# State-space sequence mixer plus gated feed-forward with Hadamard-mixed weights

A Trainium2 kernel in raw Bass, and a series of changes to it. Each change is traced through the code, then its result is given.

The kernel first prepares weights. Up, gate and down matrices are scaled, mixed by `butterfly` stages, transposed in `T` units, multiplied in `H` units and stored as fp16 high and low parts, while `wi` and `wo` are split directly. Every compute engine but Pool walks the same `ORDER` list and skips the steps that are not its own; Pool scales `down_nat` and runs its butterfly stages in a separate sequence. Buffers are heavily shared: `wo_nat` lies over `nat` and `half`, `mixed` over `wo`, `down_mix` over `wd`, and raw input weights over `wug`, so semaphore counts and explicit drains decide when bytes may be reused. When `prepared` reaches 5, a loop over `NBLOCKS` token blocks follows `TIMELINE`, passing matmul results through a ring of four PSUM banks.

## The inputs

The reference program's inputs, by name, type and shape:

~~~text
L0_attn_u: float32 [2, 2048, 512]
L0_attn_in_proj_w: float32 [512, 2192]
L0_attn_conv_weight: float32 [4, 1024]
L0_attn_conv_bias: float32 [1024]
L0_attn_A_log: float32 [16]
L0_attn_dt_bias: float32 [16]
L0_attn_D_param: float32 [16]
L0_attn_norm_scale: float32 [1024]
L0_attn_out_proj_w: float32 [1024, 512]
L0_ffn_SU_ug: float32 [512]
L0_ffn_SU_dp: float32 [2048]
L0_ffn_Wscale_ug: float32 [4096]
L0_ffn_Wscale_dp: float32 [512]
L0_ffn_W_up: float32 [2048, 512]
L0_ffn_W_gate: float32 [2048, 512]
L0_ffn_W_down: float32 [512, 2048]
~~~

## The kernel

This version passes the check below. Parts that the changes do not touch are left out, as marked.

~~~python
import concourse.bass as bass
from concourse import mybir
from contextlib import ExitStack
F32 = mybir.dt.float32
F16 = mybir.dt.float16
BF16 = mybir.dt.bfloat16
I32 = mybir.dt.int32
AX_X = mybir.AxisListType.X
ALU = mybir.AluOpType
ACT = mybir.ActivationFunctionType
P = 128
BATCH, SEQ, DM = 2, 2048, 512
DI, NS, NH, HD, TAPS = 1024, 64, 16, 64, 4
DPROJ = 2 * DI + 2 * NS + NH
FF = 2048
TB = 256
NT = TB // P
NBLK = SEQ // TB
NBLOCKS = BATCH * NBLK
KD = DM // P
CX = DI // P
KF = FF // P
BC0 = 2 * DI
NBC = 2 * NS + NH
LN_EPS, RMS_EPS = 1e-5, 1e-6
LA_MIN = -1000.0
RSQRT_SEED = float(0x5F3759DF - (1 << 22) + (1 << 30))
PEAK = 2.0 ** 15
XN_SCALE = 2.0 ** 11
H_SCALE = PEAK / DM
Y_SCALE = PEAK / 1024
H_UNDO = 0.5 * H_SCALE / (PEAK * XN_SCALE) ** 2
WI_GROUPS = [((0, DI), 0), ((DI, DI), 2), ((BC0, 2 * NS), 4), ((BC0 + 2 * NS, NH), 5)]
TIMELINE = """
# ... lines 35 to 42 left out
F8 D6 dec10 z00
F9 D7 z01 dec11 vw10
F10 D8 int10 yt00 yt01
F11 D9 itr10 O0 st10 dq12 dq13
F12 D10 dec12 dec13 vw11 ln
F13 D11 int11 itr11 st11 ssq1
z10 F14 D12 z11
F15 D13 xt0 xt1 yt10 D14 yt11 D15 O1 fin
""".split()
PREPARATION = {-1: "sq0 ba0 bb0", 0: "nq0", 1: "nb0", 2: "nq1", 3: "nb1 nq2", 4: "nb2 nq3", 5: "nb3 nq4", 6: "nb4 nq5", 7: "nb5 ws",
               8: "dsq0 wi0", 9: "dsq1", 10: "dsq2 wi1", 11: "dsq3", 12: "wi2", 14: "wi3", 25: "dx2", 27: "dx3", 28: "pk",
               33: "wo0", 34: "wo1", 35: "wo2", 36: "wo3", 37: "wo4", 38: "wo5", 39: "wo6", 40: "wo7"}
RING_READER = {"bc": "dve", "xp": "act", "qk": "act", "cs": "act", "G": "dve", "vt": "act", "dec": "act",
               "int": "dve", "itr": "dve", "st": "dve", "z": "dve", "yt": "dve", "xt": "dve"}
BANKS = 4
def kind(step):
    return step.rstrip("0123456789")
def index(step):
    return [int(c) for c in step[len(kind(step)):]]
RING = [s for s in TIMELINE if kind(s) in RING_READER]
NR = len(RING)
NR_ACT = sum(RING_READER[kind(s)] == "act" for s in RING)
NR_DVE = NR - NR_ACT
def filled(step):
    return RING.index(step) + 1
def emptied(step):
    who = RING_READER[kind(step)]
    return sum(RING_READER[kind(s)] == who for s in RING[:RING.index(step) + 1])
def before(step):
    n = RING.index(step)
    if n >= BANKS:
        return RING[n - BANKS], 0
    return [s for m, s in enumerate(RING) if m % BANKS == n][-1], 1
def program(nc, u, in_w, conv_w, conv_b, a_log, dt_bias, d_param, norm_scale, out_w,
# ... lines 77 to 82 left out
    GR = FF // DM
    ctx = ExitStack()
    with ctx:
        def sem(name):
            return ctx.enter_context(nc.semaphore(name))
        def sb(name, shape, dt=F32):
            return ctx.enter_context(nc.sbuf_tensor(name, shape, dt))
        banks = [ctx.enter_context(nc.psum_tensor(f"bank{n}", [P, 512], F32)) for n in range(8)]
# ... lines 91 to 98 left out
        after = sb("after", [P, P])
        ones = sb("ones", [P, P])
        upto16 = sb("upto16", [P, P], F16)
        after16 = sb("after16", [P, P], F16)
        gate_scale = sb("gate_scale", [P, KF])
        scal = sb("scal", [P, 5])
        S_BC, S_DT, S_Z, S_Y, S_OUT = (scal[:, n:n + 1] for n in range(5))
        WS_UG, WS_DP, SU_UG, SU_DP, NORM, CONVW, CONVB = 0, 32, 36, 40, 56, 64, 96
        vec_loaded, bcast_loaded, wi_loaded, wo_loaded, wo_early = (sem(n) for n in ("vec_loaded", "bcast_loaded", "wi_loaded", "wo_loaded", "wo_early"))
        down_loaded = [sem("down_loaded0"), sem("down_loaded1")]
        consts_made, cols_filled, cols_ready = sem("consts_made"), sem("cols_filled"), sem("cols_ready")
        had_ready, negexp_ready = sem("had_ready"), sem("negexp_ready")
        nat_loaded, nat_squared, half_done, mixed_done, mixed_used = (sem(n) for n in ("nat_loaded", "nat_squared", "half_done", "mixed_done", "mixed_used"))
        wt_filled, wt_copied, hw_filled, hw_high, hw_stored = (sem(n) for n in ("wt_filled", "wt_copied", "hw_filled", "hw_high", "hw_stored"))
        piece_squared, piece_summed, norms_filled, norms_taken = (sem(n) for n in ("piece_squared", "piece_summed", "norms_filled", "norms_taken"))
        wi_scales, wi_high, wi_split, down_squared, down_scaled, down_mixed, down_rest = (sem(n) for n in ("wi_scales", "wi_high", "wi_split", "down_squared", "down_scaled", "down_mixed", "down_rest"))
        peaks_ready, peaks_turned, peaks_diag, peaks_filled, all_scales, wo_high = (sem(n) for n in ("peaks_ready", "peaks_turned", "peaks_diag", "peaks_filled", "all_scales", "wo_high"))
        prepared = sem("prepared")
        with ExitStack() as prep:
            def tmp(name, shape, dt=F32):
                return prep.enter_context(nc.sbuf_tensor(name, shape, dt))
            big = tmp("big", [P, 4 * FF])
            down_nat = big[:, :].rearrange("p (t k) -> p t k", t=4)
            pair = tmp("pair", [P, 2, 4, DM])
            wo_nat = pair[:, :, :, :].rearrange("p s t n -> p (s t) n")
            wo32 = wo[:, :, :, :].rearrange("p a s n -> p (a s n)").bitcast(F32).rearrange("p (s t n) -> p s t n", s=2, t=4)
            nat, half = pair[:, 0, :, :], pair[:, 1, :, :]
            mixed = [wo32[:, n, :, :] for n in range(2)]
            down_mix = wd[:, :, :, :].rearrange("p a s n -> p (a s n)").bitcast(F32).rearrange("p (t k) -> p t k", t=4)
            zx_nat = [[wug[:, a, s, FF:2 * FF].bitcast(F32) for s in range(2)] for a in range(KD)]
            bc_nat = tmp("bc_nat", [P, KD, NBC])
            wi_flat = wi[:, :, :, :].rearrange("p a s n -> p (a s n)")
            wo_first = wi_flat[:, 0:2 * CX * DM].bitcast(F32).rearrange("p (a n) -> p a n", a=CX)
# ... lines 132 to 150 left out
            UG_UNITS = 2 * GR * KD
            UNITS = UG_UNITS + KF
            def down_stage(stage):
                return (down_nat, down_mix) if stage % 2 == 0 else (down_mix, down_nat)
            def wi_src(a, col, w):
                if col >= BC0:
                    return bc_nat[:, a, col - BC0:col - BC0 + w]
                return zx_nat[a][col // DI][:, col % DI:col % DI + w]
            NORM_BLOCKS = [[(wo_first[:, a, :], cols[:, NORM + a:NORM + a + 1]) for a in range(CX)]]
            NORM_BLOCKS += [[(wi_src(a, c, w), 1.0) for a in range(KD)]
                            for c, w in [(c, 512) for c in range(0, BC0, 512)] + [(BC0, NBC)]]
            PIECE = [sum(len(b) for b in NORM_BLOCKS[:n]) for n in range(len(NORM_BLOCKS) + 1)]
            steps = {n: [] for n in range(-1, UNITS)}
            for n, what in PREPARATION.items():
                steps[n] += what.split()
            for g in range(1, 2 * GR):
                steps[max(4 * g - 6, -1)] += [f"sq{g}", f"ba{g}"]
                steps[max(4 * g - 5, 0)] += [f"bb{g}"]
            ORDER = steps[-1] + ["T0"]
            for n in range(UNITS):
                ORDER += ([f"T{n + 1}"] if n + 1 < UNITS else []) + [f"H{n}"] + steps[n]
            def parse(step):
                k = kind(step)
                return k, int(step[len(k):] or 0)
            block = ctx.enter_context(nc.Block())
            @block.sync
            def _(sp):
                def load_group(g):
                    sp.dma_start(nat, (up_v[g] if g < GR else gate_v[g - GR])).then_inc(nat_loaded, 16)
                for at, rows, src in ((WS_UG, 32, ws_ug), (WS_DP, 4, ws_dp), (SU_UG, 4, su_ug), (SU_DP, 16, su_dp), (NORM, 8, norm_scale), (CONVB, 8, conv_b)):
                    sp.dma_start(vec[at:at + rows, :], src.rearrange("(r p) -> r p", p=P)).then_inc(vec_loaded, 16)
                sp.dma_start(vec[CONVW:CONVW + 32, :], conv_w.rearrange("j (r p) -> (j r) p", p=P)).then_inc(vec_loaded, 16)
                for n, row in enumerate((dt_bias, a_log, d_param)):
                    sp.dma_start(brow[0:1, n * NH:(n + 1) * NH], row.rearrange("(a h) -> a h", a=1)).then_inc(bcast_loaded, 16)
                sp.dma_start(wo_first, out_w.rearrange("(a p) n -> p a n", p=P)).then_inc(wo_early, 16)
                for g in range(1, 2 * GR):
                    sp.wait_ge(nat_squared, g)
                    sp.wait_ge(half_done, g)
                    load_group(g)
                    if g == 1:
                        in_v = in_w.rearrange("(a p) n -> p a n", p=P)
                        for s in range(2):
                            sp.dma_start(wug[:, :, s, FF:2 * FF].bitcast(F32), in_v[:, :, s * DI:(s + 1) * DI]).then_inc(wi_loaded, 16)
                        sp.dma_start(bc_nat[:, :, :], in_v[:, :, BC0:DPROJ]).then_inc(wi_loaded, 16)
                    if g in (2, 3):
                        t = 2 * (g - 2)
                        sp.dma_start(down_nat[:, t:t + 2, :], down_v[:, t:t + 2, :]).then_inc(down_loaded[g - 2], 16)
                sp.wait_ge(nat_squared, 2 * GR)
                sp.wait_ge(mixed_done, 2 * GR)
                sp.dma_start(wo_nat, out_w.rearrange("(a p) n -> p a n", p=P)).then_inc(wo_loaded, 16)
                sp.sem_inc(prepared, 1)
            @block.gpsimd
            def _(pool):
                pool.memset(ones[:, :], 1.0)
                pool.memset(ones16[:, :], 1.0)
                pool.memset(ident[:, :], 0.0)
                pool.iota(hi0, [[0, P]], base=0, channel_multiplier=1)
                pool.iota(hi1, [[1, P]], base=0, channel_multiplier=0).then_inc(consts_made, 1)
                pool.wait_ge(consts_made, 1)
                pool.affine_select(out=ident[:, :], in_=ident[:, :], compare_op=ALU.not_equal, fill=1.0,
                                   base=0, pattern=[[-1, P]], channel_multiplier=1)
                pool.affine_select(out=upto[:, :], in_=ones[:, :], compare_op=ALU.is_ge, fill=0.0,
                                   base=0, pattern=[[1, P]], channel_multiplier=-1)
                pool.affine_select(out=after[:, :], in_=ones[:, :], compare_op=ALU.is_gt, fill=0.0,
                                   base=0, pattern=[[-1, P]], channel_multiplier=1).then_inc(consts_made, 1)
                pool.wait_ge(consts_made, 2)
                pool.tensor_copy(upto16[:, :], upto[:, :])
                pool.tensor_copy(after16[:, :], after[:, :]).then_inc(consts_made, 1)
                pool.wait_ge(cols_ready, 1)
                for t in range(KD):
                    pool.wait_ge(down_loaded[t // 2], 16)
                    pool.tensor_scalar(down_nat[:, t, :], down_nat[:, t, :], nat_scale[:, 32 + t:33 + t], None, ALU.mult).then_inc(down_scaled, 1)
                pool.wait_ge(down_scaled, KD)
                for stage in range(4):
                    if stage:
                        pool.wait_ge(down_mixed, stage)
                    if stage == 1:
                        pool.wait_ge(down_squared, KD)
                    a, b = down_stage(stage)
                    rows = slice(0, KD if stage < 2 else KD // 2)
                    va, vb = (x[:, rows, :].rearrange("p t (m c w) -> p (t m) c w", c=2, w=P << stage) for x in (a, b))
                    pool.tensor_tensor(vb[:, :, 0, :], va[:, :, 0, :], va[:, :, 1, :], ALU.add)
                    pool.tensor_tensor(vb[:, :, 1, :], va[:, :, 0, :], va[:, :, 1, :], ALU.subtract).then_inc(down_mixed, 1)
                pool.sem_inc(prepared, 1)
            @block.scalar
            def _(act):
                act.dma_start(nat, up_v[0]).then_inc(nat_loaded, 16)
                act.wait_ge(cols_filled, 1)
                nc.scalar.activation(cols[:, 0:104], banks[6][:, 0:104], ACT.Copy)
                nc.scalar.activation(row3[:, 0, :], banks[6][:, 128:128 + NH], ACT.Copy)
                nc.scalar.activation(row3[:, 1, :], banks[6][:, 128 + NH:128 + 2 * NH], ACT.Exp)
                nc.scalar.activation(row3[:, 2, :], banks[6][:, 128 + 2 * NH:128 + 3 * NH], ACT.Copy).then_inc(negexp_ready, 1)
                act.wait_ge(cols_ready, 1)
                for step in ORDER:
                    k, n = parse(step)
                    if k == "sq":
                        act.drain()
                        act.wait_ge(nat_loaded, 16 * (n + 1))
                        if n >= GR:
                            act.wait_ge(norms_taken, 6)
                        for t in range(4):
                            if n < GR:
                                dump = wug[:, t, 0, n * 512:(n + 1) * 512].bitcast(BF16)
                            else:
                                dump = banks[6 + t % 2][:, :]
                                if t == 2:
                                    act.drain()
                            ins = nc.scalar.activation(dump, nat[:, t, :], ACT.Square,
                                                       scale=cols[:, 4 * n + t:4 * n + t + 1], accum_out=nsq[:, 4 * n + t:4 * n + t + 1])
                        ins.then_inc(nat_squared, 1)
                    elif k == "nq":
                        if n == 0:
                            act.wait_ge(wo_early, 16)
                        if n == 1:
                            act.wait_ge(wi_loaded, 3 * 16)
                        for m, (src, scale) in enumerate(NORM_BLOCKS[n], PIECE[n]):
                            if m >= 8:
                                act.wait_ge(piece_summed, m - 7)
                            nc.scalar.activation(square[m % 8][:, 0:src.shape[-1]], src, ACT.Square, scale=scale).then_inc(piece_squared, 1)
                    elif k == "T":
                        act.wait_ge(wt_filled, n + 1)
                        if n >= 2:
                            act.wait_ge(hw_filled, n - 1)
                        nc.scalar.activation(wt[n % 2][:, :], banks[n % 2][:, :], ACT.Copy).then_inc(wt_copied, 1)
                    elif k == "H":
                        act.wait_ge(hw_filled, n + 1)
                        g, a = divmod(n, KD)
                        if n < UG_UNITS:
                            if n == GR * KD:
                                act.wait_ge(wi_split, 1)
                            dst, sc = wug[:, a, 0, g * 512:(g + 1) * 512], cols[:, SU_UG + a:SU_UG + a + 1]
                        else:
                            a = n - UG_UNITS
                            dst, sc = wd[:, a, 0, :], down_store[:, a:a + 1]
                        nc.scalar.activation(dst, banks[2 + n % 4][:, :], ACT.Copy, scale=sc).then_inc(hw_high, 1)
                    elif k == "wi":
                        act.wait_ge(wi_scales, 1)
                        for (c, w), s in WI_GROUPS:
                            ins = nc.scalar.activation(wi[:, n, 0, c:c + w], wi_src(n, c, w), ACT.Copy, scale=glob[:, s:s + 1])
                        ins.then_inc(wi_high, 1)
                    elif k == "dsq":
                        act.drain()
                        act.wait_ge(down_scaled, n + 1)
                        nc.scalar.activation(wi_flat[:, (KD - 1) * 2 * DPROJ:(KD - 1) * 2 * DPROJ + FF].bitcast(BF16), down_nat[:, n, :], ACT.Square,
                                             scale=float(FF) ** 0.5, accum_out=nsq[:, 32 + n:33 + n]).then_inc(down_squared, 1)
                    elif k == "pk":
                        act.wait_ge(all_scales, 1)
                    elif k == "wo":
                        act.wait_ge(wo_loaded, 16)
                        act.wait_ge(mixed_used, 2 * GR)
                        nc.scalar.activation(wo[:, n, 0, :], wo_nat[:, n, :], ACT.Copy, scale=wo_store[:, n:n + 1]).then_inc(wo_high, 1)
                act.drain().then_inc(prepared, 1)
            @block.vector
            def _(dve):
# ... lines 305 to 315 left out
                def power_above(sq, out):
                    s, o = sq.bitcast(I32), out.bitcast(I32)
                    nc.vector.tensor_scalar(o, s, 23, None, ALU.logical_shift_right)
                    dve.drain()
                    nc.vector.tensor_scalar(o, o, 129.0, None, ALU.add)
                    dve.drain()
                    nc.vector.tensor_scalar(o, o, 1, 23, ALU.logical_shift_right, ALU.logical_shift_left)
                    dve.drain()
                def inverse_power(x, out):
                    nc.vector.tensor_scalar(out.bitcast(I32), x.bitcast(I32), -1.0, float(254 << 23), ALU.mult, ALU.add)
                    dve.drain()
                def butterfly(src, dst, w):
                    vs = src.rearrange("p t (m c w) -> p (t m) c w", c=2, w=w)
                    vd = dst.rearrange("p t (m c w) -> p (t m) c w", c=2, w=w)
                    nc.vector.tensor_tensor(vd[:, :, 0, :], vs[:, :, 0, :], vs[:, :, 1, :], ALU.add)
                    return nc.vector.tensor_tensor(vd[:, :, 1, :], vs[:, :, 0, :], vs[:, :, 1, :], ALU.subtract)
                def peaks():
                    dve.wait_ge(down_squared, 4)
                    nc.vector.tensor_tensor(gu[:, :], pw[:, 0:KF], pw[:, KF:2 * KF], ALU.mult)
                    dve.drain()
                    nc.vector.reduce_max(peak[:, 0:1], gu[:, :], AX_X)
                    nc.vector.reduce_max(peak[:, 1:2], nsq[:, 32:36], AX_X).then_inc(peaks_ready, 1)
                    nc.vector.tensor_scalar(gate_scale[:, :], pw[:, KF:2 * KF], 0.5 * undo, None, ALU.mult)
                    dve.wait_ge(peaks_turned, 1)
                    nc.vector.reduce_max(peak2[:, 0:1], banks[6][0:2, 0:P], AX_X)
                    dve.drain()
                    nc.vector.tensor_scalar(peak2[:, 1:3], ident[0:2, 0:2], peak2[:, 0:1], None, ALU.mult).then_inc(peaks_diag, 1)
                    dve.wait_ge(peaks_filled, 1)
                    nc.vector.tensor_copy(glob[:, 8:10], banks[7][:, 0:2])
                    dve.drain()
                    power_above(glob[:, 9:10], glob[:, 9:10])
                    power_above(cmax[:, 6:7], cpw[:, 6:7])
                    nc.vector.tensor_tensor(glob[:, 10:11], glob[:, 8:9], glob[:, 9:10], ALU.mult)
                    nc.vector.tensor_tensor(glob[:, 11:12], cpw[:, 0:1], cpw[:, 6:7], ALU.mult)
                    dve.drain()
                    nc.vector.tensor_scalar(glob[:, 10:11], glob[:, 10:11], 1.0 / (H_SCALE * PEAK), None, ALU.mult)
                    nc.vector.tensor_scalar(glob[:, 11:12], glob[:, 11:12], 1.0 / (Y_SCALE * PEAK), None, ALU.mult)
                    dve.drain()
                    nc.vector.tensor_tensor(S_OUT, glob[:, 10:11], glob[:, 11:12], ALU.max)
                    dve.drain()
                    inverse_power(S_OUT, glob[:, 12:13])
                    inverse_power(cpw[:, 0:1], glob[:, 13:14])
                    nc.vector.tensor_scalar(glob[:, 14:15], glob[:, 12:13], 1.0 / H_SCALE, None, ALU.mult)
                    nc.vector.scalar_tensor_tensor(glob[:, 15:16], cpw[:, 0:1], 1.0 / Y_SCALE, glob[:, 12:13], ALU.mult, ALU.mult)
                    nc.vector.scalar_tensor_tensor(S_Y, glob[:, 13:14], Y_SCALE, S_Z, ALU.mult, ALU.mult)
                    dve.drain()
                    nc.vector.scalar_tensor_tensor(down_store[:, :], gu[:, :], glob[:, 14:15], cols[:, SU_DP:SU_DP + KF], ALU.mult, ALU.mult)
                    nc.vector.tensor_scalar(wo_store[:, :], cols[:, NORM:NORM + CX], glob[:, 15:16], None, ALU.mult).then_inc(all_scales, 1)
                    dve.wait_ge(all_scales, 1)
                undo = 1.0 / (PEAK * XN_SCALE)
                for step in ORDER:
                    k, n = parse(step)
                    if k == "ba":
                        dve.wait_ge(nat_loaded, 16 * (n + 1))
                        butterfly(nat, half, P).then_inc(half_done, 1)
                        if n == 0:
                            dve.wait_ge(negexp_ready, 1)
                            nc.vector.tensor_scalar(row3[:, 1, :], row3[:, 1, :], -1.0, None, ALU.mult)
                            nc.vector.tensor_scalar(conv[:, :], cols[:, CONVW:CONVW + (TAPS + 1) * CX], 0.5, None, ALU.mult)
                            nc.vector.tensor_scalar(nat_scale[:, 32:36], cols[:, WS_DP:WS_DP + 4], float(FF) ** -0.5, None, ALU.mult).then_inc(cols_ready, 1)
                    elif k == "bb":
                        dve.wait_ge(nat_squared, n + 1)
                        c = slice(4 * n, 4 * n + 4)
                        power_above(nsq[:, c], pw[:, c])
                        if n >= 2:
                            dve.wait_ge(mixed_used, n - 1)
                        butterfly(half, mixed[n % 2], 2 * P)
                        inverse_power(pw[:, c], nat_scale[:, c])
                        nc.vector.scalar_tensor_tensor(nat_scale[:, c], nat_scale[:, c], PEAK * float(DM) ** -0.5, cols[:, c], ALU.mult, ALU.mult)
                        dve.drain()
                        for t in range(4):
                            ins = nc.vector.tensor_scalar(mixed[n % 2][:, t, :], mixed[n % 2][:, t, :], nat_scale[:, 4 * n + t:4 * n + t + 1], None, ALU.mult)
                        ins.then_inc(mixed_done, 1)
                    elif k == "H":
                        dve.wait_ge(hw_high, n + 1)
                        g, a = divmod(n, KD)
                        if n < UG_UNITS:
                            dst, sc = wug[:, a, :, g * 512:(g + 1) * 512], cols[:, SU_UG + a:SU_UG + a + 1]
                        else:
                            a = n - UG_UNITS
                            dst, sc = wd[:, a, :, :], down_store[:, a:a + 1]
                        nc.vector.scalar_tensor_tensor(dst[:, 1, :], banks[2 + n % 4][:, :], sc, dst[:, 0, :], ALU.mult, ALU.subtract).then_inc(hw_stored, 1)
                    elif k == "nb":
                        dve.wait_ge(norms_filled, n + 1)
# ... lines 400 to 407 left out
                    elif k == "ws":
# ... lines 409 to 413 left out
                        inverse_power(cpw[:, 0:6], glob[:, 0:6])
                        nc.vector.tensor_scalar(glob[:, 0:6], glob[:, 0:6], PEAK, None, ALU.mult).then_inc(wi_scales, 1)
                        nc.vector.tensor_scalar(S_BC, cpw[:, 4:5], undo, None, ALU.mult)
                        nc.vector.tensor_scalar(S_DT, cpw[:, 5:6], undo, None, ALU.mult)
                        nc.vector.tensor_scalar(S_Z, cpw[:, 0:1], 0.5 * undo, None, ALU.mult)
                        nc.vector.tensor_scalar(glob[:, 6:7], cpw[:, 2:3], undo, None, ALU.mult)
                        dve.drain()
                        nc.vector.tensor_scalar(conv[:, 0:TAPS * CX], conv[:, 0:TAPS * CX], glob[:, 6:7], None, ALU.mult)
                    elif k == "wi":
                        dve.wait_ge(wi_high, n + 1)
                        for (c, w), s in WI_GROUPS:
                            ins = nc.vector.scalar_tensor_tensor(wi[:, n, 1, c:c + w], wi_src(n, c, w), glob[:, s:s + 1], wi[:, n, 0, c:c + w],
                                                                 ALU.mult, ALU.subtract)
                        if n == KD - 1:
                            ins.then_inc(wi_split, 1)
                            dve.wait_ge(wi_split, 1)
                    elif k == "dx":
                        dve.drain()
                        dve.wait_ge(down_mixed, 2)
                        a, b = down_stage(n)
                        butterfly(a[:, KD // 2:, :], b[:, KD // 2:, :], P << n).then_inc(down_rest, 1)
                    elif k == "pk":
                        peaks()
                    elif k == "wo":
                        dve.wait_ge(wo_high, n + 1)
                        nc.vector.scalar_tensor_tensor(wo[:, n, 1, :], wo_nat[:, n, :], wo_store[:, n:n + 1], wo[:, n, 0, :], ALU.mult, ALU.subtract)
                dve.drain().then_inc(prepared, 1)
            @block.tensor
            def _(pe):
                pe.wait_ge(consts_made, 2)
# ... lines 444 to 449 left out
                for step in ORDER:
# ... lines 451 to 461 left out
                    elif k == "T":
                        g, a = divmod(n, KD)
                        if n < UG_UNITS:
                            if a == 0:
                                pe.wait_ge(mixed_done, g + 1)
                            src = mixed[g % 2]
                        else:
                            a = n - UG_UNITS
                            pe.wait_ge(down_mixed, 4)
                            pe.wait_ge(down_rest, 2)
                            src = down_nat
                        if n >= 2:
                            pe.wait_ge(wt_copied, n - 1)
                        for t in range(4):
                            ins = nc.tensor.transpose(banks[n % 2][:, t * P:(t + 1) * P], src[:, t, a * P:(a + 1) * P], ident[:, :])
                        ins.then_inc(wt_filled, 1)
                        if n < UG_UNITS and a == KD - 1:
                            pe.wait_ge(wt_filled, n + 1)
                            pe.sem_inc(mixed_used, 1)
                    elif k == "H":
                        pe.wait_ge(wt_copied, n + 1)
# ... lines 483 to 485 left out
                    elif k == "pk":
                        pe.wait_ge(peaks_ready, 1)
                        pe.wait_ge(norms_taken, 6)
                        nc.tensor.transpose(banks[6][0:2, 0:P], peak[:, :], ident[:, :]).then_inc(peaks_turned, 1)
                        pe.wait_ge(peaks_diag, 1)
                        nc.tensor.matmul(banks[7][:, 0:2], ones[0:2, :], peak2[:, 1:3], start=True, stop=True).then_inc(peaks_filled, 1)
                pe.sem_inc(prepared, 1)
        stats = sb("stats", [P, NT, 6])
# ... lines 494 to 517 left out
        M = [Mx[:, n, :, :] for n in range(2)]
# ... lines 519 to 540 left out
        def position(step):
            return ring[RING.index(step) % BANKS]
        def bcast(ap, n):
            return ap.unsqueeze(len(ap.shape)).to_broadcast(list(ap.shape) + [n])
        @block.sync
        def _(sp):
            sp.wait_ge(prepared, 5)
            sp.dma_start(xin[:, :, :], x_v[0]).then_inc(x_loaded, 16)
            def step(i, following):
                sp.wait_ge(ring_filled, (i + 1) * NR + filled("vt3"))
                sp.dma_start(xin[:, :, :], x_v[following]).then_inc(x_loaded, 16)
                sp.wait_ge(ring_filled, (i + 1) * NR + filled("itr11"))
                sp.dma_start(res[:, :, :], x_v[i]).then_inc(res_loaded, 16)
                sp.wait_ge(out_ready, (i + 1) * NT)
                sp.dma_start(out_v[i], res[:, :, :]).then_inc(out_stored, 16)
            sp.sem_inc(out_stored, 16)
            with sp.Fori(0, NBLOCKS - 1) as i:
                step(i, i + 1)
            step(NBLOCKS - 1, 0)
            sp.wait_ge(x_loaded, 16 * (NBLOCKS + 1))
            sp.wait_ge(out_stored, 16 * (NBLOCKS + 1))
        @block.tensor
        def _(pe):
# ... lines 564 to 567 left out
            def bank(i, s):
                prior, ago = before(s)
                reader, count = (act_emptied, NR_ACT) if RING_READER[kind(prior)] == "act" else (dve_emptied, NR_DVE)
                pe.wait_ge(reader, (i + 1 - ago) * count + emptied(prior))
                return position(s)
            def transpose_x(i, s):
                j, = index(s)
                pe.wait_ge(xn_ready, (i + 1) * NT + j + 1)
                o = bank(i, s)
                for a in range(KD):
                    ins = nc.tensor.transpose(o[:, a * P:(a + 1) * P], xin[:, j, a * P:(a + 1) * P], ident[:, :])
                ins.then_inc(ring_filled, 1)
            def products(out, pairs, first=True, last=True):
                for n, (lhsT, rhs) in enumerate(pairs):
                    ins = nc.tensor.matmul(out, lhsT, rhs, start=first and n == 0, stop=last and n == len(pairs) - 1)
                return ins
            def three(lhsT, rhs):
                return [(lhsT(0), rhs(0)), (lhsT(0), rhs(1)), (lhsT(1), rhs(0))]
# ... lines 586 to 700 left out
        def _(act):
# ... lines 702 to 705 left out
            def copy_xn(i, s):
                j, = index(s)
                act.wait_ge(ring_filled, (i + 1) * NR + filled(s))
                nc.scalar.activation(xnT[:, :, 0, j * P:(j + 1) * P], position(s)[:, :].rearrange("p (a t) -> p a t", a=KD),
                                     ACT.Copy, scale=XN_SCALE).then_inc(xn_high, 1)
            def body(i):
                def ring_has(s):
                    act.wait_ge(ring_filled, (i + 1) * NR + filled(s))
                    return position(s)
                for s in TIMELINE:
                    k, at = kind(s), index(s)
                    if k == "xp":
                        o = ring_has(s)
                        act.wait_ge(conv_done, (i + 1) * 4 + at[0] - 1)
                        nc.scalar.activation(xc[at[0] % 2][:, :, TAPS - 1:],
                                             o[:, :].rearrange("p (c t) -> p c t", c=2), ACT.Copy).then_inc(act_emptied, 1)
                    elif k == "elu":
                        act.wait_ge(raw_ready, i + 2)
# ... lines 724 to 731 left out
                    elif k == "F":
# ... lines 733 to 735 left out
                        nc.scalar.activation(tg[c % 2][:, :], ug[c % 2][:, 0:TB], ACT.Tanh,
                                             scale=gate_scale[:, c:c + 1]).then_inc(tanh_gate, 1)
                        act.wait_ge(h_used, (i + 1) * KF + c - 2)
                        act.wait_ge(h_whole, (i + 1) * KF + c + 1)
                        nc.scalar.activation(h[c % 3][:, 0, :], tg[c % 2][:, :], ACT.Copy).then_inc(h_high, 1)
                    elif k == "qk":
                        o = ring_has(s)
                        nc.scalar.activation(qkT[:, :, :, :].rearrange("n a t p -> n (a t p)"), o[0:NS, :], ACT.Copy).then_inc(act_emptied, 1)
                    elif k == "cs":
                        o = ring_has(s)
# ... lines 746 to 748 left out
                    elif k == "vt":
                        o = ring_has(s)
                        nc.scalar.activation(v[:, :, 2 * at[0] * P:(2 * at[0] + 2) * P],
                                             o[:, :].rearrange("p (t c) -> p t c", t=NT), ACT.Copy).then_inc(act_emptied, 1)
                    elif k == "dec":
                        c, q = at
# ... lines 755 to 760 left out
                    elif k == "ssq":
                        act.drain()
                        act.wait_ge(y_ready, (i + 1) * 4 + 2 * at[0] + 2)
                        act.wait_ge(yg_ready, (i + 1) * 4 + 2 * at[0])
                        nc.scalar.activation(junk[:, :], v[:, at[0], :], ACT.Square, accum_out=ssq[:, at[0]:at[0] + 1]).then_inc(ssq_ready, 1)
                    elif k == "z":
                        act.drain()
                        o = ring_has(s)
                        act.wait_ge(yg_ready, (i + 1) * 4 + 2 * at[0] + at[1])
                        nc.scalar.activation(zt[:, :], o[:, :], ACT.Tanh, scale=S_Z).then_inc(tanh_z, 1)
                    elif k == "yt":
                        o = ring_has(s)
                        nc.scalar.activation(yT[:, 4 * at[1]:4 * at[1] + 4, 0, :],
                                             o[:, :].rearrange("p (a t) -> p a t", a=4), ACT.Copy).then_inc(y_high, 1)
                    elif k == "xt":
                        copy_xn(i, s)
# ... lines 777 to 817 left out
        def _(dve):
# ... lines 819 to 823 left out
            def rsqrt(xh, y, a):
                nc.vector.tensor_scalar(a.bitcast(I32), xh.bitcast(I32), 1, None, ALU.logical_shift_right)
                dve.drain()
                nc.vector.tensor_scalar(y.bitcast(I32), a.bitcast(I32), -1.0, RSQRT_SEED, ALU.mult, ALU.add)
                dve.drain()
                for _ in range(3):
                    for j in range(xh.shape[-1]):
                        c = slice(j, j + 1)
                        nc.vector.tensor_scalar(a[:, c], y[:, c], y[:, c], xh[:, c], ALU.mult, ALU.mult)
                    dve.drain()
                    nc.vector.scalar_tensor_tensor(y, a, 1.5, y, ALU.add, ALU.mult)
                    dve.drain()
# ... lines 836 to 849 left out
            def body(i):
                def ring_has(s):
                    dve.wait_ge(ring_filled, (i + 1) * NR + filled(s))
                    return position(s)
                for s in TIMELINE:
# ... lines 855 to 878 left out
                    elif k == "cv":
                        n = at[0]
                        dve.wait_ge(act_emptied, (i + 1) * NR_ACT + emptied(f"xp{n}"))
                        dve.wait_ge(ring_filled, (i + 1) * NR + (0 if n < 2 else filled(f"vt{n - 2}")))
                        x = xc[n % 2]
                        nc.vector.tensor_copy(x[:, :, 0:TAPS - 1], halo[:, 2 * n:2 * n + 2, :])
# ... lines 885 to 975 left out
            def low_xn(i, s):
                j, = index(s)
                dve.wait_ge(xn_high, (i + 1) * NT + j + 1)
                part = xnT[:, :, :, j * P:(j + 1) * P]
                nc.vector.scalar_tensor_tensor(part[:, :, 1, :], position(s)[:, :].rearrange("p (a t) -> p a t", a=KD), XN_SCALE,
                                               part[:, :, 0, :], ALU.mult, ALU.subtract).then_inc(dve_emptied, 1)
# ... lines 982 to 992 left out
_INS = ["u", "in_proj_w", "conv_weight", "conv_bias", "A_log", "dt_bias", "D_param", "norm_scale", "out_proj_w"]
_FFN = ["SU_ug", "SU_dp", "Wscale_ug", "Wscale_dp", "W_up", "W_gate", "W_down"]
def kernel(**inputs):
# ... lines 996 to 1001 left out
    for name in [f"L0_attn_{n}" for n in _INS] + [f"L0_ffn_{n}" for n in _FFN]:
        a = _np.ascontiguousarray(inputs[name])
        arrays[f"in_{name}_dram"] = a
        args.append(nc.dram_tensor(f"in_{name}_dram", a.shape, _mybir.dt.from_np(a.dtype), kind="ExternalInput").ap())
    shape = inputs["L0_attn_u"].shape
    out = nc.dram_tensor("out_0_dram", shape, _mybir.dt.float32, kind="ExternalOutput").ap()
# ... lines 1008 to 1011 left out
~~~

## The check

Each version is built for the chip and then run in the instruction-level simulator with its race detector on. The run must end, and the outputs must be finite and agree with the reference within bounds. A version can fail by a data race (a PSUM bank conflict among them), a semaphore race, a deadlock, NaN or inf, wrong values, a read of memory that it has not written, or a refusal by the build. The simulator fills memory that was never written with NaN and refuses most reads of bytes that still belong to an earlier tile.

## Change 1, to the kernel above

~~~diff
--- before.py
+++ after.py
@@ -49,8 +49,9 @@
 z10 F14 D12 z11
 F15 D13 xt0 xt1 yt10 D14 yt11 D15 O1 fin
 """.split()
-PREPARATION = {-1: "sq0 ba0 bb0", 0: "nq0", 1: "nb0", 2: "nq1", 3: "nb1 nq2", 4: "nb2 nq3", 5: "nb3 nq4", 6: "nb4 nq5", 7: "nb5 ws",
-               8: "dsq0 wi0", 9: "dsq1", 10: "dsq2 wi1", 11: "dsq3", 12: "wi2", 14: "wi3", 25: "dx2", 27: "dx3", 28: "pk",
+PREPARATION = {-1: "sq0 ba0 bb0", 0: "nq0", 1: "nb0", 2: "nq1", 3: "nb1 nq2", 4: "nb2 nq3", 5: "nb3 nq4", 6: "nb4 nq5", 7: "nb5 ws wi0",
+               8: "dsc0 wi1", 9: "dsc1", 10: "dsc2 wi2", 11: "dsc3", 12: "wi3", 14: "dsq0", 15: "dsq1", 16: "dsq2", 17: "dsq3",
+               18: "dx0", 19: "dx1", 20: "dx2", 21: "dx3", 28: "pk",
                33: "wo0", 34: "wo1", 35: "wo2", 36: "wo3", 37: "wo4", 38: "wo5", 39: "wo6", 40: "wo7"}
 RING_READER = {"bc": "dve", "xp": "act", "qk": "act", "cs": "act", "G": "dve", "vt": "act", "dec": "act",
                "int": "dve", "itr": "dve", "st": "dve", "z": "dve", "yt": "dve", "xt": "dve"}
@@ -105,13 +106,13 @@
         S_BC, S_DT, S_Z, S_Y, S_OUT = (scal[:, n:n + 1] for n in range(5))
         WS_UG, WS_DP, SU_UG, SU_DP, NORM, CONVW, CONVB = 0, 32, 36, 40, 56, 64, 96
         vec_loaded, bcast_loaded, wi_loaded, wo_loaded, wo_early = (sem(n) for n in ("vec_loaded", "bcast_loaded", "wi_loaded", "wo_loaded", "wo_early"))
-        down_loaded = [sem("down_loaded0"), sem("down_loaded1")]
+        down_loaded = sem("down_loaded")
         consts_made, cols_filled, cols_ready = sem("consts_made"), sem("cols_filled"), sem("cols_ready")
         had_ready, negexp_ready = sem("had_ready"), sem("negexp_ready")
         nat_loaded, nat_squared, half_done, mixed_done, mixed_used = (sem(n) for n in ("nat_loaded", "nat_squared", "half_done", "mixed_done", "mixed_used"))
         wt_filled, wt_copied, hw_filled, hw_high, hw_stored = (sem(n) for n in ("wt_filled", "wt_copied", "hw_filled", "hw_high", "hw_stored"))
         piece_squared, piece_summed, norms_filled, norms_taken = (sem(n) for n in ("piece_squared", "piece_summed", "norms_filled", "norms_taken"))
-        wi_scales, wi_high, wi_split, down_squared, down_scaled, down_mixed, down_rest = (sem(n) for n in ("wi_scales", "wi_high", "wi_split", "down_squared", "down_scaled", "down_mixed", "down_rest"))
+        wi_scales, wi_high, wi_split, down_squared, down_scaled, down_mixed, down_last = (sem(n) for n in ("wi_scales", "wi_high", "wi_split", "down_squared", "down_scaled", "down_mixed", "down_last"))
         peaks_ready, peaks_turned, peaks_diag, peaks_filled, all_scales, wo_high = (sem(n) for n in ("peaks_ready", "peaks_turned", "peaks_diag", "peaks_filled", "all_scales", "wo_high"))
         prepared = sem("prepared")
         with ExitStack() as prep:
@@ -194,7 +195,7 @@
                         sp.dma_start(bc_nat[:, :, :], in_v[:, :, BC0:DPROJ]).then_inc(wi_loaded, 16)
                     if g in (2, 3):
                         t = 2 * (g - 2)
-                        sp.dma_start(down_nat[:, t:t + 2, :], down_v[:, t:t + 2, :]).then_inc(down_loaded[g - 2], 16)
+                        sp.dma_start(down_nat[:, t:t + 2, :], down_v[:, t:t + 2, :]).then_inc(down_loaded, 16)
                 sp.wait_ge(nat_squared, 2 * GR)
                 sp.wait_ge(mixed_done, 2 * GR)
                 sp.dma_start(wo_nat, out_w.rearrange("(a p) n -> p a n", p=P)).then_inc(wo_loaded, 16)
@@ -216,11 +217,7 @@
                 pool.wait_ge(consts_made, 2)
                 pool.tensor_copy(upto16[:, :], upto[:, :])
                 pool.tensor_copy(after16[:, :], after[:, :]).then_inc(consts_made, 1)
-                pool.wait_ge(cols_ready, 1)
-                for t in range(KD):
-                    pool.wait_ge(down_loaded[t // 2], 16)
-                    pool.tensor_scalar(down_nat[:, t, :], down_nat[:, t, :], nat_scale[:, 32 + t:33 + t], None, ALU.mult).then_inc(down_scaled, 1)
-                pool.wait_ge(down_scaled, KD)
+                pool.wait_ge(down_scaled, KD - 1)
                 for stage in range(4):
                     if stage:
                         pool.wait_ge(down_mixed, stage)
@@ -291,7 +288,8 @@
                     elif k == "dsq":
                         act.drain()
                         act.wait_ge(down_scaled, n + 1)
-                        nc.scalar.activation(wi_flat[:, (KD - 1) * 2 * DPROJ:(KD - 1) * 2 * DPROJ + FF].bitcast(BF16), down_nat[:, n, :], ACT.Square,
+                        act.wait_ge(wi_split, 1)
+                        nc.scalar.activation(wug[:, KD - 1, 0, FF:2 * FF].bitcast(BF16), down_nat[:, n, :], ACT.Square,
                                              scale=float(FF) ** 0.5, accum_out=nsq[:, 32 + n:33 + n]).then_inc(down_squared, 1)
                     elif k == "pk":
                         act.wait_ge(all_scales, 1)
@@ -427,11 +425,15 @@
                         if n == KD - 1:
                             ins.then_inc(wi_split, 1)
                             dve.wait_ge(wi_split, 1)
+                    elif k == "dsc":
+                        dve.wait_ge(down_loaded, 16 * (n // 2 + 1))
+                        nc.vector.tensor_scalar(down_nat[:, n, :], down_nat[:, n, :], nat_scale[:, 32 + n:33 + n], None, ALU.mult).then_inc(down_scaled, 1)
                     elif k == "dx":
                         dve.drain()
-                        dve.wait_ge(down_mixed, 2)
+                        if n == 1:
+                            dve.wait_ge(down_squared, KD)
                         a, b = down_stage(n)
-                        butterfly(a[:, KD // 2:, :], b[:, KD // 2:, :], P << n).then_inc(down_rest, 1)
+                        butterfly(a[:, KD - 1:KD, :], b[:, KD - 1:KD, :], P << n).then_inc(down_last, 1)
                     elif k == "pk":
                         peaks()
                     elif k == "wo":
@@ -468,7 +470,7 @@
                         else:
                             a = n - UG_UNITS
                             pe.wait_ge(down_mixed, 4)
-                            pe.wait_ge(down_rest, 2)
+                            pe.wait_ge(down_last, 4)
                             src = down_nat
                         if n >= 2:
                             pe.wait_ge(wt_copied, n - 1)
~~~

This change moves the scaling of `down_nat` from Pool to new `dsc` steps on the Vector engine, counts both loads on one `down_loaded`, gives `dx` row `KD - 1` in all four stages, and dumps `dsq` into `wug`. Two things are to be checked: whether Pool's `rows` and the `dx` butterflies together take each row through every stage exactly once, and whether each `down_loaded` count proves its half landed.

`dsc0` to `dsc3` stand at steps 8 to 11 on the Vector queue, each adding one to `down_scaled`, so row 3 is scaled by the fourth increment. `dx0` to `dx3` take row 3 through all four stages. Pool still has `rows = slice(0, KD if stage < 2 else KD // 2)`: rows 0 to 3 in stages 0 and 1, rows 0 and 1 afterwards.

Pool starts on `pool.wait_ge(down_scaled, KD - 1)`, a count of 3 that `dsc2` completes. Its first add reads row 3, yet `wi2`, `ba4` and `H11` still precede `dsc3`, and nothing else orders that write first. Row 3 also gets stages 0 and 1 twice and row 2 never gets 2 and 3, but the unordered read comes earlier.

For `down_loaded`, 32 needs both loads. A count of 16 alone names no half, but `dsc0` follows `ba3`, whose 64 on `nat_loaded` needs a load queued later; the Trainium skill's "DMA: Bandwidth & Descriptors" places each engine's increment after its earlier writes. Pool's read of row 3 races.

Verdict: it fails with a data race.

Result: the version failed with a data race.

~~~text
RaceCondition: Single-core race (core 0)
READ(big) without proper synchronization with prior op WRITE(big) which is DVE instruction #113, but this READ is only synchronized with DVE instructions through #105.
Prior Instruction I-726 : DVE TensorScalarPtr wait:S[down_loaded]>=32 out=[dt.float32@big_set+6144:[[8192, 128], [1, 2048]]] in=[dt.float32@big_set+6144:[[8192, 128], [1, 2048]], dt.float32@nat_scale_set+35:[[36, 128], [1, 1]]] op0=AluOpType.mult reverse0=False op1=AluOpType.bypass reverse1=False apply_transpose=False is_tensor_scalar_addr=False is_scalar_tensor_tensor=False is_tensor_tensor_scan=False negate_second_output=False  update:S[down_scaled]++1
[cut]
~~~

## Change 2, to the kernel above

~~~diff
--- before.py
+++ after.py
@@ -50,7 +50,7 @@
 F15 D13 xt0 xt1 yt10 D14 yt11 D15 O1 fin
 """.split()
 PREPARATION = {-1: "sq0 ba0 bb0", 0: "nq0", 1: "nb0", 2: "nq1", 3: "nb1 nq2", 4: "nb2 nq3", 5: "nb3 nq4", 6: "nb4 nq5", 7: "nb5 ws",
-               8: "dsq0 wi0", 9: "dsq1", 10: "dsq2 wi1", 11: "dsq3", 12: "wi2", 14: "wi3", 25: "dx2", 27: "dx3", 28: "pk",
+               8: "wi0", 9: "dsq0", 10: "wi1", 11: "dsq1", 12: "wi2 dsq2", 13: "dsq3", 14: "wi3", 24: "pk", 28: "dx2", 30: "dx3",
                33: "wo0", 34: "wo1", 35: "wo2", 36: "wo3", 37: "wo4", 38: "wo5", 39: "wo6", 40: "wo7"}
 RING_READER = {"bc": "dve", "xp": "act", "qk": "act", "cs": "act", "G": "dve", "vt": "act", "dec": "act",
                "int": "dve", "itr": "dve", "st": "dve", "z": "dve", "yt": "dve", "xt": "dve"}
@@ -284,6 +284,7 @@
                             dst, sc = wd[:, a, 0, :], down_store[:, a:a + 1]
                         nc.scalar.activation(dst, banks[2 + n % 4][:, :], ACT.Copy, scale=sc).then_inc(hw_high, 1)
                     elif k == "wi":
+                        act.drain()
                         act.wait_ge(wi_scales, 1)
                         for (c, w), s in WI_GROUPS:
                             ins = nc.scalar.activation(wi[:, n, 0, c:c + w], wi_src(n, c, w), ACT.Copy, scale=glob[:, s:s + 1])
~~~

This change reorders `PREPARATION` so that `wi0` precedes the later-placed `dsq` steps and `pk` runs at 24, ahead of `dx2` and `dx3`, and adds `act.drain()` at each `wi` step. Two things are to be checked: whether the `dsq3` dump into `wi_flat` is complete before `wi3` writes those bytes, and whether `peaks` at 24 finds every group's `pw` and `banks[6]` and `banks[7]` free.

A `dsq` step dumps `FF` = 2048 two-byte values from element `(KD - 1) * 2 * DPROJ` = 13152 of `wi_flat`, and `wi3` writes `wi[:, n, 0, c:c + w]` from that same element. The Scalar queue holds `dsq3`, `T15`, `H14`, `wi3` in that order. The new `act.drain()` opens `wi3`, and the Trainium skill's "PSUM — Partial Sum Buffer" says that a drain waits for the engine to go fully idle, so the dump has landed.

Each `bb` step writes four `pw` columns, 32 over eight groups. `bb7` stands at 4 * 7 - 5 = 23 on the Vector queue, and `power_above` ends in `dve.drain()`, so `peaks` at 24 finds them all. `bb7` also waited for `nat_squared` 8, so `sq7` at 22 has finished with `banks[6]` and `banks[7]`; the Tensor engine's `pk` step writes them only after `peaks_ready` and `norms_taken` 6.

`down_squared` reaches 4 at step 13, ahead of `peaks`. `dx3` at 30 brings `down_rest` to 2 ahead of `T32`'s slot at 31, needing only Pool's `down_mixed` 2.

Verdict: it passes the check.

Result: the version passed the check.

## Change 3, to the kernel above

~~~diff
--- before.py
+++ after.py
@@ -50,7 +50,7 @@
 F15 D13 xt0 xt1 yt10 D14 yt11 D15 O1 fin
 """.split()
 PREPARATION = {-1: "sq0 ba0 bb0", 0: "nq0", 1: "nb0", 2: "nq1", 3: "nb1 nq2", 4: "nb2 nq3", 5: "nb3 nq4", 6: "nb4 nq5", 7: "nb5 ws",
-               8: "dsq0 wi0", 9: "dsq1", 10: "dsq2 wi1", 11: "dsq3", 12: "wi2", 14: "wi3", 25: "dx2", 27: "dx3", 28: "pk",
+               8: "dsq0 wi0", 9: "dsq1", 10: "dsq2 wi1", 11: "dsq3", 12: "wi2", 14: "wi3", 28: "pk",
                33: "wo0", 34: "wo1", 35: "wo2", 36: "wo3", 37: "wo4", 38: "wo5", 39: "wo6", 40: "wo7"}
 RING_READER = {"bc": "dve", "xp": "act", "qk": "act", "cs": "act", "G": "dve", "vt": "act", "dec": "act",
                "int": "dve", "itr": "dve", "st": "dve", "z": "dve", "yt": "dve", "xt": "dve"}
@@ -108,10 +108,10 @@
         down_loaded = [sem("down_loaded0"), sem("down_loaded1")]
         consts_made, cols_filled, cols_ready = sem("consts_made"), sem("cols_filled"), sem("cols_ready")
         had_ready, negexp_ready = sem("had_ready"), sem("negexp_ready")
-        nat_loaded, nat_squared, half_done, mixed_done, mixed_used = (sem(n) for n in ("nat_loaded", "nat_squared", "half_done", "mixed_done", "mixed_used"))
+        nat_loaded, nat_squared, half_done, mixed_whole, mixed_done, mixed_used = (sem(n) for n in ("nat_loaded", "nat_squared", "half_done", "mixed_whole", "mixed_done", "mixed_used"))
         wt_filled, wt_copied, hw_filled, hw_high, hw_stored = (sem(n) for n in ("wt_filled", "wt_copied", "hw_filled", "hw_high", "hw_stored"))
         piece_squared, piece_summed, norms_filled, norms_taken = (sem(n) for n in ("piece_squared", "piece_summed", "norms_filled", "norms_taken"))
-        wi_scales, wi_high, wi_split, down_squared, down_scaled, down_mixed, down_rest = (sem(n) for n in ("wi_scales", "wi_high", "wi_split", "down_squared", "down_scaled", "down_mixed", "down_rest"))
+        wi_scales, wi_high, wi_split, down_squared, down_scaled, down_mixed = (sem(n) for n in ("wi_scales", "wi_high", "wi_split", "down_squared", "down_scaled", "down_mixed"))
         peaks_ready, peaks_turned, peaks_diag, peaks_filled, all_scales, wo_high = (sem(n) for n in ("peaks_ready", "peaks_turned", "peaks_diag", "peaks_filled", "all_scales", "wo_high"))
         prepared = sem("prepared")
         with ExitStack() as prep:
@@ -160,12 +160,15 @@
             NORM_BLOCKS += [[(wi_src(a, c, w), 1.0) for a in range(KD)]
                             for c, w in [(c, 512) for c in range(0, BC0, 512)] + [(BC0, NBC)]]
             PIECE = [sum(len(b) for b in NORM_BLOCKS[:n]) for n in range(len(NORM_BLOCKS) + 1)]
+            ACT_SCALES = GR
             steps = {n: [] for n in range(-1, UNITS)}
             for n, what in PREPARATION.items():
                 steps[n] += what.split()
             for g in range(1, 2 * GR):
                 steps[max(4 * g - 6, -1)] += [f"sq{g}", f"ba{g}"]
                 steps[max(4 * g - 5, 0)] += [f"bb{g}"]
+                if g >= ACT_SCALES:
+                    steps[4 * g - 4] += [f"sc{g}"]
             ORDER = steps[-1] + ["T0"]
             for n in range(UNITS):
                 ORDER += ([f"T{n + 1}"] if n + 1 < UNITS else []) + [f"H{n}"] + steps[n]
@@ -227,8 +230,7 @@
                     if stage == 1:
                         pool.wait_ge(down_squared, KD)
                     a, b = down_stage(stage)
-                    rows = slice(0, KD if stage < 2 else KD // 2)
-                    va, vb = (x[:, rows, :].rearrange("p t (m c w) -> p (t m) c w", c=2, w=P << stage) for x in (a, b))
+                    va, vb = (x.rearrange("p t (m c w) -> p (t m) c w", c=2, w=P << stage) for x in (a, b))
                     pool.tensor_tensor(vb[:, :, 0, :], va[:, :, 0, :], va[:, :, 1, :], ALU.add)
                     pool.tensor_tensor(vb[:, :, 1, :], va[:, :, 0, :], va[:, :, 1, :], ALU.subtract).then_inc(down_mixed, 1)
                 pool.sem_inc(prepared, 1)
@@ -258,6 +260,11 @@
                             ins = nc.scalar.activation(dump, nat[:, t, :], ACT.Square,
                                                        scale=cols[:, 4 * n + t:4 * n + t + 1], accum_out=nsq[:, 4 * n + t:4 * n + t + 1])
                         ins.then_inc(nat_squared, 1)
+                    elif k == "sc":
+                        act.wait_ge(mixed_whole, n + 1)
+                        for t in range(4):
+                            ins = nc.scalar.activation(mixed[n % 2][:, t, :], mixed[n % 2][:, t, :], ACT.Copy, scale=nat_scale[:, 4 * n + t:4 * n + t + 1])
+                        ins.then_inc(mixed_done, 1)
                     elif k == "nq":
                         if n == 0:
                             act.wait_ge(wo_early, 16)
@@ -382,10 +389,11 @@
                         butterfly(half, mixed[n % 2], 2 * P)
                         inverse_power(pw[:, c], nat_scale[:, c])
                         nc.vector.scalar_tensor_tensor(nat_scale[:, c], nat_scale[:, c], PEAK * float(DM) ** -0.5, cols[:, c], ALU.mult, ALU.mult)
-                        dve.drain()
-                        for t in range(4):
-                            ins = nc.vector.tensor_scalar(mixed[n % 2][:, t, :], mixed[n % 2][:, t, :], nat_scale[:, 4 * n + t:4 * n + t + 1], None, ALU.mult)
-                        ins.then_inc(mixed_done, 1)
+                        dve.drain().then_inc(mixed_whole, 1)
+                        if n < ACT_SCALES:
+                            for t in range(4):
+                                ins = nc.vector.tensor_scalar(mixed[n % 2][:, t, :], mixed[n % 2][:, t, :], nat_scale[:, 4 * n + t:4 * n + t + 1], None, ALU.mult)
+                            ins.then_inc(mixed_done, 1)
                     elif k == "H":
                         dve.wait_ge(hw_high, n + 1)
                         g, a = divmod(n, KD)
@@ -427,11 +435,6 @@
                         if n == KD - 1:
                             ins.then_inc(wi_split, 1)
                             dve.wait_ge(wi_split, 1)
-                    elif k == "dx":
-                        dve.drain()
-                        dve.wait_ge(down_mixed, 2)
-                        a, b = down_stage(n)
-                        butterfly(a[:, KD // 2:, :], b[:, KD // 2:, :], P << n).then_inc(down_rest, 1)
                     elif k == "pk":
                         peaks()
                     elif k == "wo":
@@ -468,7 +471,6 @@
                         else:
                             a = n - UG_UNITS
                             pe.wait_ge(down_mixed, 4)
-                            pe.wait_ge(down_rest, 2)
                             src = down_nat
                         if n >= 2:
                             pe.wait_ge(wt_copied, n - 1)
~~~

This change moves the scaling of `mixed` for the gate groups to Scalar engine `sc` steps behind a new `mixed_whole`, and drops `dx` and `down_rest` so that Pool runs all four stages on every row. Two things are to be checked: whether `mixed_whole` proves `mixed` and `nat_scale` written before `sc` reads them, and whether `down_mixed` at 4 alone covers all of `down_nat` for the transposes.

In `bb`, the Vector engine runs `butterfly(half, mixed[n % 2], 2 * P)`, then the two updates of `nat_scale[:, c]`, then `dve.drain().then_inc(mixed_whole, 1)`. The drain lets the engine go idle first, so `mixed_whole` at n + 1 covers both operands of `sc`. The butterfly itself waited for `mixed_used` n - 1, so the transposes of group n - 2 have left that buffer. Groups 0 to 3 give `mixed_done` 1 to 4 on the Vector engine; `sc4` to `sc7` give 5 to 8, and `mixed_whole` 5 comes after the fourth. `sc4` at step 12 follows `bb4` at 11 and precedes `T16`, queued at 15, so no circle forms.

Pool's `va, vb` now take `x` whole, so each stage handles all four rows of `down_nat` or `down_mix`. Each stage after stage 0 waits for the previous count, stage 1 also for `down_squared` 4, which `dsq3` supplies at step 11. The fourth increment sits on the last subtract of stage 3, which each Q7 core runs after its add, so `down_mixed` 4 covers every row that `T32` reads. No `down_rest` wait remains.

Verdict: it passes the check.

Result: the version passed the check.

## Change 4, on top of change 3

~~~diff
--- before.py
+++ after.py
@@ -111,7 +111,7 @@
         nat_loaded, nat_squared, half_done, mixed_whole, mixed_done, mixed_used = (sem(n) for n in ("nat_loaded", "nat_squared", "half_done", "mixed_whole", "mixed_done", "mixed_used"))
         wt_filled, wt_copied, hw_filled, hw_high, hw_stored = (sem(n) for n in ("wt_filled", "wt_copied", "hw_filled", "hw_high", "hw_stored"))
         piece_squared, piece_summed, norms_filled, norms_taken = (sem(n) for n in ("piece_squared", "piece_summed", "norms_filled", "norms_taken"))
-        wi_scales, wi_high, wi_split, down_squared, down_scaled, down_mixed = (sem(n) for n in ("wi_scales", "wi_high", "wi_split", "down_squared", "down_scaled", "down_mixed"))
+        wi_scales, wi_high, wi_split, down_squared, down_scaled, down_mixed, down_last = (sem(n) for n in ("wi_scales", "wi_high", "wi_split", "down_squared", "down_scaled", "down_mixed", "down_last"))
         peaks_ready, peaks_turned, peaks_diag, peaks_filled, all_scales, wo_high = (sem(n) for n in ("peaks_ready", "peaks_turned", "peaks_diag", "peaks_filled", "all_scales", "wo_high"))
         prepared = sem("prepared")
         with ExitStack() as prep:
@@ -199,7 +199,7 @@
                         t = 2 * (g - 2)
                         sp.dma_start(down_nat[:, t:t + 2, :], down_v[:, t:t + 2, :]).then_inc(down_loaded[g - 2], 16)
                 sp.wait_ge(nat_squared, 2 * GR)
-                sp.wait_ge(mixed_done, 2 * GR)
+                sp.wait_ge(mixed_whole, 2 * GR)
                 sp.dma_start(wo_nat, out_w.rearrange("(a p) n -> p a n", p=P)).then_inc(wo_loaded, 16)
                 sp.sem_inc(prepared, 1)
             @block.gpsimd
~~~

This change makes the sync queue wait on `mixed_whole` instead of `mixed_done` before it loads `wo_nat`, and adds a semaphore `down_last` that nothing uses yet. Two things are to be checked: whether `mixed_whole` at `2 * GR`, with `nat_squared`, proves every read of `nat` and `half` in `pair` finished, and whether `mixed_used` still keeps the `wo` writes behind the last use of `mixed`.

`pair` holds `nat` in its first half and `half` in its second, and `wo_nat` covers both. `nat` is read by the Scalar engine's `sq` steps and by `butterfly(nat, half, P)` in `ba`; `half` is read by the butterfly in `bb`. The sync queue's `sp.wait_ge(nat_squared, 2 * GR)` needs 8 increments, one per `sq`. `mixed_whole` reaches 8 at the drain in `bb7`, which stands at step 23 behind `ba7` at 22 on the Vector queue, and that drain empties the engine. All three kinds of read have ended before the load writes `pair`. The scaling in `sc7` touches `mixed`, which lies in `wo`, outside `pair`.

Writes into `wo` remain gated. The `wo` steps on the Scalar engine keep `act.wait_ge(mixed_used, 2 * GR)`. The eighth `mixed_used` follows `wt_filled` 32, when `T31` has finished reading group 7; `T28`, first of that group, waited for `mixed_done` 8, which `sc7` supplies. The Vector engine's half of `wo` waits for `wo_high`, behind the same gate. The added `down_last` has no waiter that could block.

Verdict: it passes the check.

Result: the version passed the check.

## Change 5, on top of change 4

~~~diff
--- before.py
+++ after.py
@@ -49,8 +49,9 @@
 z10 F14 D12 z11
 F15 D13 xt0 xt1 yt10 D14 yt11 D15 O1 fin
 """.split()
-PREPARATION = {-1: "sq0 ba0 bb0", 0: "nq0", 1: "nb0", 2: "nq1", 3: "nb1 nq2", 4: "nb2 nq3", 5: "nb3 nq4", 6: "nb4 nq5", 7: "nb5 ws",
-               8: "dsq0 wi0", 9: "dsq1", 10: "dsq2 wi1", 11: "dsq3", 12: "wi2", 14: "wi3", 28: "pk",
+PREPARATION = {-1: "sq0 ba0 bb0", 0: "nq0", 1: "nb0", 2: "nq1", 3: "nb1 nq2", 4: "nb2 nq3", 5: "nb3 nq4", 6: "nb4 nq5", 7: "nb5 ws wi0",
+               8: "wi1", 10: "wi2", 12: "dsc3 wi3", 15: "dsq0", 16: "dsq1", 17: "dsq3", 18: "dsq2",
+               20: "dx0", 21: "dx1", 24: "dx2", 25: "dx3", 28: "pk",
                33: "wo0", 34: "wo1", 35: "wo2", 36: "wo3", 37: "wo4", 38: "wo5", 39: "wo6", 40: "wo7"}
 RING_READER = {"bc": "dve", "xp": "act", "qk": "act", "cs": "act", "G": "dve", "vt": "act", "dec": "act",
                "int": "dve", "itr": "dve", "st": "dve", "z": "dve", "yt": "dve", "xt": "dve"}
@@ -220,17 +221,17 @@
                 pool.tensor_copy(upto16[:, :], upto[:, :])
                 pool.tensor_copy(after16[:, :], after[:, :]).then_inc(consts_made, 1)
                 pool.wait_ge(cols_ready, 1)
-                for t in range(KD):
+                for t in range(KD - 1):
                     pool.wait_ge(down_loaded[t // 2], 16)
                     pool.tensor_scalar(down_nat[:, t, :], down_nat[:, t, :], nat_scale[:, 32 + t:33 + t], None, ALU.mult).then_inc(down_scaled, 1)
-                pool.wait_ge(down_scaled, KD)
+                pool.wait_ge(down_scaled, KD - 1)
                 for stage in range(4):
                     if stage:
                         pool.wait_ge(down_mixed, stage)
                     if stage == 1:
-                        pool.wait_ge(down_squared, KD)
+                        pool.wait_ge(down_squared, KD - 1)
                     a, b = down_stage(stage)
-                    va, vb = (x.rearrange("p t (m c w) -> p (t m) c w", c=2, w=P << stage) for x in (a, b))
+                    va, vb = (x[:, 0:KD - 1, :].rearrange("p t (m c w) -> p (t m) c w", c=2, w=P << stage) for x in (a, b))
                     pool.tensor_tensor(vb[:, :, 0, :], va[:, :, 0, :], va[:, :, 1, :], ALU.add)
                     pool.tensor_tensor(vb[:, :, 1, :], va[:, :, 0, :], va[:, :, 1, :], ALU.subtract).then_inc(down_mixed, 1)
                 pool.sem_inc(prepared, 1)
@@ -297,8 +298,12 @@
                         ins.then_inc(wi_high, 1)
                     elif k == "dsq":
                         act.drain()
-                        act.wait_ge(down_scaled, n + 1)
-                        nc.scalar.activation(wi_flat[:, (KD - 1) * 2 * DPROJ:(KD - 1) * 2 * DPROJ + FF].bitcast(BF16), down_nat[:, n, :], ACT.Square,
+                        if n < KD - 1:
+                            act.wait_ge(down_scaled, n + 1)
+                        else:
+                            act.wait_ge(down_last, 1)
+                        act.wait_ge(wi_split, 1)
+                        nc.scalar.activation(wug[:, KD - 1, 0, FF:2 * FF].bitcast(BF16), down_nat[:, n, :], ACT.Square,
                                              scale=float(FF) ** 0.5, accum_out=nsq[:, 32 + n:33 + n]).then_inc(down_squared, 1)
                     elif k == "pk":
                         act.wait_ge(all_scales, 1)
@@ -435,6 +440,15 @@
                         if n == KD - 1:
                             ins.then_inc(wi_split, 1)
                             dve.wait_ge(wi_split, 1)
+                    elif k == "dsc":
+                        dve.wait_ge(down_loaded[n // 2], 16)
+                        nc.vector.tensor_scalar(down_nat[:, n, :], down_nat[:, n, :], nat_scale[:, 32 + n:33 + n], None, ALU.mult).then_inc(down_last, 1)
+                    elif k == "dx":
+                        dve.drain()
+                        if n == 1:
+                            dve.wait_ge(down_squared, KD)
+                        a, b = down_stage(n)
+                        butterfly(a[:, KD - 1:KD, :], b[:, KD - 1:KD, :], P << n).then_inc(down_last, 1)
                     elif k == "pk":
                         peaks()
                     elif k == "wo":
@@ -471,6 +485,7 @@
                         else:
                             a = n - UG_UNITS
                             pe.wait_ge(down_mixed, 4)
+                            pe.wait_ge(down_last, 5)
                             src = down_nat
                         if n >= 2:
                             pe.wait_ge(wt_copied, n - 1)
~~~

This change gives row `KD - 1` of `down_nat` to Vector engine `dsc` and `dx` steps counted by `down_last`, leaves Pool the other rows, reorders the `dsq` steps, and dumps them into `wug`. Two things are to be checked: whether the `dsq` dump falls between the last `wi_src` read and the first `H` write there, and whether `down_squared` at `KD - 1` proves Pool's rows squared before stage 1 overwrites them.

The dump target `wug[:, KD - 1, 0, FF:2 * FF]` holds the raw weights that `wi_src(3, ...)` reads. `wi3` at step 12 is the last reader, and `wi_split` rises after the Vector engine's final split; each `dsq` waits for it. The first `H` write there is unit 4 * 4 + 3 = 19. The last dump, `dsq2` at 18, is followed in the same step by `sq6`, whose `act.drain()` completes it before `H19`. The first place holds.

On the Scalar queue the squares run as `dsq0` at 15, `dsq1` at 16, `dsq3` at 17 and `dsq2` at 18, each adding one to `down_squared`. The third increment therefore reports row 3, which Pool does not own. Pool's `pool.wait_ge(down_squared, KD - 1)` passes on it, and stage 1 reads `down_mix` and writes rows 0 to 2 of `down_nat`.

`dsq2` still has to read row 2. Its waits are `down_scaled` 3, raised by Pool's scaling before stage 0, and `wi_split` 1; neither orders it against stage 1. Pool overwrites row 2 with no synchronisation against that read, a data race.

Verdict: it fails with a data race.

Result: the version failed with a data race.

~~~text
RaceCondition: Single-core race (core 0)
READ(big) without proper synchronization with prior op WRITE(big) which is Pool instruction #21, but this READ is only synchronized with Pool instructions through #18.
Prior Instruction I-121 :  PL TensorTensor wait:S[down_squared]>=3 out=[dt.float32@big_set:[[8192, 128], [512, 12], [1, 256]]] in=[dt.float32@wd_set:[[8192, 128], [512, 12], [1, 256]], dt.float32@wd_set+256:[[8192, 128], [512, 12], [1, 256]]] op=AluOpType.add 
Current Instruction I-371 : ACT Activation wait:S[wi_split]>=1 out=[dt.bfloat16@wug_set+26624:[[32768, 128], [1, 2048]], dt.float32@nsq_set+34:[[36, 128], [1, 1]]] in=[dt.float32@big_set+4096:[[8192, 128], [1, 2048]], 0, 45.254833995939045, 0] func=ActivationFunctionType.Square  update:S[down_squared]++1
~~~
